# A change to a kernel

A Trainium2 kernel in raw Bass. Each change is traced through the code before it is run; then its result is given, and at the end why.

## The inputs

From the reference program:

~~~python
kernel_name = 'mk_seq_preln_d2_jaxref_r8_5cf0f2'
~~~

The reference program's inputs, by name, type and shape:

~~~text
L0_attn_x: float32 [1, 2048, 128]
L0_attn_w_qkv: float32 [384, 128]
L0_attn_w_out: float32 [128, 128]
L0_attn_gamma: float32 [128]
L0_attn_beta: float32 [128]
L0_ffn_W_r: float32 [128, 128]
L0_ffn_W_k: float32 [128, 128]
L0_ffn_W_v: float32 [128, 128]
L0_ffn_mu_r: float32 [128]
L0_ffn_mu_k: float32 [128]
L1_attn_Wq: float32 [128, 128]
L1_attn_Wk: float32 [128, 128]
L1_attn_Wv: float32 [128, 128]
L1_attn_Wp: float32 [128, 128]
L1_attn_bp: float32 [128]
L1_ffn_router_w: float32 [16, 128]
L1_ffn_correction_bias: float32 [16]
L1_ffn_gate_w: float32 [16, 128, 32]
L1_ffn_up_w: float32 [16, 128, 32]
L1_ffn_down_w: float32 [16, 32, 128]
L1_ffn_shared_gate_w: float32 [256, 128]
L1_ffn_shared_up_w: float32 [256, 128]
L1_ffn_shared_down_w: float32 [128, 256]
~~~

## The kernel

This version passes the check below. Parts that the changes do not touch are left out, as marked.

~~~python
from contextlib import ExitStack
import concourse.bass as bass
import numpy as np
from concourse import mybir
F32 = mybir.dt.float32
BF16 = mybir.dt.bfloat16
U32 = mybir.dt.uint32
ALU = mybir.AluOpType
ACT = mybir.ActivationFunctionType
AX = mybir.AxisListType
P = 128
T, C = 2048, 128
NT = T // P
H, HD = 16, 8
PAD = 16
CHUNK = 512
NC = T // CHUNK
TPC = CHUNK // P
EPS = 1e-5
HIGH, MID, LOW = range(3)
PAIRS = [(HIGH, HIGH), (HIGH, MID), (HIGH, LOW), (MID, HIGH), (MID, MID), (LOW, HIGH)]
RUNS = [[(0, 3, HIGH, 0), (3, 2, MID, 0), (5, 1, LOW, 0)], [(0, 3, HIGH, 1), (3, 2, HIGH, 1), (5, 1, HIGH, 0)]]
ROW_BIAS = HD * len(PAIRS)
ROW_MAX = ROW_BIAS + 3
ROW_PAD = ROW_MAX + 3
KR = 96
WK = PAD + T + PAD
HALF = 16
QB = P - 2 * HALF
NB = -(-T // QB)
G = 4
HG = H // G
VC = HD + 1
SECOND_HALF = (PAD + T // 2 - P) // QB + 1
MASKED = -1e30
LAST_BANKS = (4, 5, 0, 1)
E, TOPK, EG, TOPG, HE, HS = 16, 4, 4, 2, 32, 256
MT_R = E * HE // P
MT_S = HS // P
MT = MT_R + MT_S
EARLY = 14
MT_ORDER = list(range(MT_R, MT)) + list(range(MT_R))
class Count:
    def __init__(self, eng, sem, base=0):
        self.eng, self.sem, self.n = eng, sem, base
    def up(self, ins):
        ins.then_inc(self.sem, 1)
        self.n = self.n + 1
    def settle(self):
        self.eng.wait_ge(self.sem, self.n)
def build(nc, a, out):
    ctx = ExitStack()
    with ctx:
        def sb(name, shape, dt=F32):
            return ctx.enter_context(nc.sbuf_tensor(name, shape, dt))
        def sem(name):
            return ctx.enter_context(nc.semaphore(name))
        QA = sb("QA", [P, H, T], BF16)
        KA = sb("KA", [P, H, WK], BF16)
        X = sb("X", [P, NT, C])
        big = sb("big", [P, G * T])
        OT = big[:, :].rearrange("p (g n) -> p g n", g=G)
        q_parts = big[:, 0:3 * T // 2].bitcast(BF16).rearrange("p (i n) -> p i n", i=3)
        k_parts = big[:, 3 * T // 2:3 * (T + WK) // 2].bitcast(BF16).rearrange("p (i n) -> p i n", i=3)
        V = sb("V", [P, NB, H, VC])
        V1 = V[:, 0:NT, :, :]
        ring = sb("ring", [P, 8 * CHUNK + 64])
        PR = ring[:, 0:8 * CHUNK].rearrange("p (b n) -> p b n", b=8)
        XT = ring[:, 0:WK]
        xhat = ring[:, WK:WK + 2 * CHUNK].rearrange("p (b t c) -> p b t c", b=2, t=TPC)
        resid = ring[:, WK + 2 * CHUNK:WK + 4 * CHUNK].rearrange("p (b n) -> p b n", b=2)
        vflat = V[:, :, :, :].rearrange("p a b c -> p (a b c)")
        mix = vflat[:, 0:6 * CHUNK].rearrange("p (b n) -> p b n", b=6)
        On = vflat[:, 0:2 * C].rearrange("p (b c) -> p b c", b=2)
        OnT = vflat[:, 2 * C:4 * C].rearrange("p (b c) -> p b c", b=2)
        wqkv = [sb("wqkv0", [P, 3 * C]), sb("wqkv1", [P, 3 * C])]
        wo = [sb("wo0", [P, C]), sb("wo1", [P, C])]
        wmix = sb("wmix", [P, 3, C])
        vecs = sb("vecs", [P, 6])
        GAMMA, BETA, MU_R, MU_K, OM_R, OM_K = (vecs[:, i:i + 1] for i in range(6))
        ident = sb("ident", [P, P])
        identb = sb("identb", [P, P], BF16)
        maskA = sb("maskA", [P, HG, P], BF16)
        maskB = sb("maskB", [P, HG, QB], BF16)
        bp = sb("bp", [P, C])
        half = sb("half", [P, TPC])
        stats = sb("stats", [P, TPC, 6])
        mv = sb("mv", [P, NT, 2])
        rs = sb("rs", [P, NT])
        rs1 = sb("rs1", [P, NT])
        tmp4 = sb("tmp4", [P, 3, NT])
        rawmax = sb("rawmax", [P, 2, 32])
        rowmax = sb("rowmax", [P, 16])
        negres = sb("negres", [P, 16])
        mparts = sb("mparts", [P, P], BF16)
        zero16 = sb("zero16", [P, 16])
        minus_max = sb("minus_max", [P, 16])
        mrow = sb("mrow", [48, P], BF16)
        rz = sb("rz", [P, 2, H])
        qaf = QA[:, :, :].rearrange("p h n -> p (h n)").bitcast(F32)
        gate = qaf[:, 0:512]
        upw = qaf[:, 512:1024]
        down = qaf[:, 1024:1536].rearrange("p (m c) -> p m c", m=MT_R)
        sgate = qaf[:, 1536:1792]
        sup = qaf[:, 1792:2048]
        sdown = qaf[:, 2048:2304].rearrange("p (m c) -> p m c", m=MT_S)
        router = qaf[:, 2304:2320]
        cbias = qaf[:, 2320:2336]
        spread = qaf[:, 2336:2336 + 256].bitcast(BF16).rearrange("p (m n) -> p m n", m=MT_R)
        combT = qaf[:, 2600:2600 + T // 2].bitcast(BF16)
        silu = qaf[:, 3700:3700 + 2 * CHUNK].rearrange("p (b n) -> p b n", b=2)
        hid = qaf[:, 4800:4800 + 3 * MT * CHUNK].rearrange("p (b m n) -> p b m n", b=3, m=MT)
        kaf = KA[:, :, :].rearrange("p h n -> p (h n)").bitcast(F32)
        rt = kaf[:, 0:16 * NT * E].rearrange("p (b t e) -> p b t e", b=16, t=NT)
        pre = kaf[:, 10 * NT * E:16 * NT * E].rearrange("p (b t e) -> p b t e", b=3, t=NT)
        combp = kaf[:, 16 * NT * E:16 * NT * E + NT * 24].bitcast(BF16).rearrange("p (t i) -> p t i", t=NT)
        ps = ctx.enter_context(nc.psum_tensor("ps", [P, 8, CHUNK], F32))
        q_kept = nc.dram_tensor("q_kept", [3, HD, H, T], BF16).ap()
        k_kept = nc.dram_tensor("k_kept", [3, HD, H, WK], BF16).ap()
        x_d = a["x"].rearrange("(c t p) n -> c p t n", c=NC, p=P)
        out_d = out.rearrange("(c t p) n -> c p t n", c=NC, p=P)
        x_in = [sem(f"x_in{c}") for c in range(NC)]
        w_in = sem("w_in")
        w2_in = sem("w2_in")
        bp_added = sem("bp_added")
        ones_ready = sem("ones_ready")
        om_ready = sem("om_ready")
        x_ready = [None] + [sem(f"x_ready{n}") for n in (1, 2, 3)]
        stats_ready = [sem(f"stats_ready{n}") for n in range(4)]
        rstd_ready = [sem(f"rstd_ready{n}") for n in range(4)]
# ... lines 131 to 136 left out
        L = range(2)
# ... lines 138 to 148 left out
        a_made = [sem(f"a_made{n}") for n in L]
        a_read = [sem(f"a_read{n}") for n in L]
        mparts_ready = [sem(f"mparts_ready{n}") for n in L]
        mid_max = [sem(f"mid_max{n}") for n in L]
        rowmax_ready = sem("rowmax_ready")
        mt_made = [sem(f"mt_made{n}") for n in L]
        mrow_ready = [sem(f"mrow_ready{n}") for n in L]
        mrow_in = [sem(f"mrow_in{n}") for n in L]
        b_made = [sem(f"b_made{n}") for n in L]
        exp_done = [sem(f"exp_done{n}") for n in L]
        pv_done = [sem(f"pv_done{n}") for n in L]
        o_kept = [sem(f"o_kept{n}") for n in L]
        o_turned = [sem(f"o_turned{n}") for n in L]
        on_ready = [sem(f"on_ready{n}") for n in L]
        on_turned = [sem(f"on_turned{n}") for n in L]
        ont_ready = [sem(f"ont_ready{n}") for n in L]
        proj_made = [sem(f"proj_made{n}") for n in L]
        mixed = sem("mixed")
        rk_made = sem("rk_made")
        sig_ready = sem("sig_ready")
        relu_ready = sem("relu_ready")
        kact_ready = sem("kact_ready")
        vm_made = sem("vm_made")
        logits_made = sem("logits_made")
        scores_ready = sem("scores_ready")
        comb_ready = sem("comb_ready")
        comb_turned = sem("comb_turned")
        combT_ready = sem("combT_ready")
        g_made = sem("g_made")
        u_made = sem("u_made")
        silu_ready = sem("silu_ready")
        gu_ready = sem("gu_ready")
        cb_made = sem("cb_made")
        hid_ready = sem("hid_ready")
        down_made = sem("down_made")
        y_ready = sem("y_ready")
        stored = sem("stored")
        block = ctx.enter_context(nc.Block())
        def part(s, i, c):
            first = c * CHUNK + s * PAD
            return (q_parts, k_parts)[s][:, i, first:first + CHUNK]
        @block.sync
        def _(sp):
            def weight(dst, src, s=w_in):
                sp.dma_start(dst, src).then_inc(s, 16)
            sp.dma_start(X[:, 0:TPC, :], x_d[0]).then_inc(x_in[0], 16)
            weight(ident[:, :], a["ident"])
            weight(vecs[:, 0:4], a["vecs"])
            weight(wqkv[0][:, :], a["wqkv0"])
            for c in range(1, NC):
                sp.dma_start(X[:, c * TPC:(c + 1) * TPC, :], x_d[c]).then_inc(x_in[c], 16)
            weight(identb[:, :], a["identb"], w2_in)
            weight(maskA[:, :, :], a["maskA"], w2_in)
            weight(maskB[:, :, :], a["maskB"], w2_in)
            weight(wo[0][:, :], a["wo0"], w2_in)
            weight(wmix[:, :, :], a["wmix"], w2_in)
            weight(wqkv[1][:, :], a["wqkv1"], w2_in)
            weight(wo[1][:, :], a["wo1"], w2_in)
            weight(bp[:, :], a["bp_rows"], w2_in)
            def operands(n):
                if n == 1:
                    sp.wait_ge(b_made[0], NB * HG)
                    sp.wait_ge(mrow_in[0], 48 * NB)
                if n == 0:
                    sp.dma_start(QA[ROW_BIAS:ROW_BIAS + 3, :, :], a["ones"][:, :, 0:T]).then_inc(rows_in[n], 16)
                    sp.dma_start(QA[ROW_MAX:KR, :, :], a["zeros"][:, :, 0:T]).then_inc(rows_in[n], 16)
                    sp.dma_start(KA[ROW_PAD:KR, :, :], a["zeros"][0:KR - ROW_PAD]).then_inc(rows_in[n], 16)
                    sp.dma_start(KA[ROW_MAX:ROW_MAX + 3, :, :], a["ones"]).then_inc(rows_in[n], 16)
                else:
                    sp.dma_start(QA[ROW_MAX:ROW_MAX + 3, :, :], a["zeros"][0:3, :, 0:T]).then_inc(rows_in[n], 16)
                sp.dma_start(KA[ROW_BIAS:ROW_BIAS + 3, :, :], a[f"kbias{n}"]).then_inc(rows_in[n], 16)
                for c in range(NC):
                    for s in range(2):
                        sp.wait_ge(high_ready[n], 2 * c + s + 1)
                        sp.wait_ge(low_ready[n], 2 * c + s + 1)
                        first = c * CHUNK + (PAD if s and (c or n) else 0)
# ... lines 225 to 234 left out
                if n == 0:
                    return
                sp.wait_ge(parts_kept[n], 2 * NC * 16)
                for g in range(G):
# ... lines 239 to 250 left out
            def load_pair(i, half_):
                q_cols = slice(half_ * T // 2, (half_ + 1) * T // 2)
                k_cols = (slice(0, PAD + T // 2), slice(PAD + T // 2, WK))[half_]
                rows = slice(HD * i, HD * (i + 1))
                sp.dma_start(QA[rows, :, q_cols], q_kept[PAIRS[i][0], :, :, q_cols]).then_inc(qk_in[0][half_], 16)
                sp.dma_start(KA[rows, :, k_cols], k_kept[PAIRS[i][1], :, :, k_cols]).then_inc(qk_in[0][half_], 16)
            operands(0)
            for t in range(NB):
                sp.wait_ge(mrow_ready[0], t + 1)
                nq = min(QB, T - t * QB)
                for i in range(3):
                    sp.dma_start(QA[ROW_MAX + i:ROW_MAX + i + 1, :, t * QB:t * QB + nq],
                                 mrow[16 * i:16 * i + 16, 0:nq]).then_inc(mrow_in[0], 16)
                if t < len(PAIRS):
                    if t == 0:
                        sp.wait_ge(parts_kept[0], 2 * NC * 16)
                    load_pair(t, 1)
            operands(1)
            with sp.Fori(0, NC) as qc:
                for g in range(G):
                    sp.wait_ge(mrow_ready[1], qc * G + g + 1)
                    for hh in range(HG):
                        sp.dma_start(QA[ROW_MAX:ROW_MAX + 3, g * HG + hh, bass.ds(qc * CHUNK, CHUNK)],
                                     mrow[12 * hh:12 * hh + 12, :]).then_inc(mrow_in[1], 16)
            sp.wait_ge(b_made[1], NC * G * NT * HG)
            for dst, name in ((gate, "gate"), (upw, "up"), (down, "down"), (sgate, "sgate"), (sup, "sup"),
# ... lines 277 to 283 left out
        def _(pe):
            def turn_xhat(n, c, banks):
                pe.wait_ge(xhat_ready[n], c + 1)
                if c >= 2:
                    pe.wait_ge(xt_ready[n], c - 1)
                for i in range(TPC):
                    mm = pe.transpose(ps[:, banks[c % 2], i * P:(i + 1) * P], xhat[:, c % 2, i, :], ident[:, :])
                mm.then_inc(turned[n], 1)
            def qk(n, c):
                pe.wait_ge(xt_ready[2 * n], c + 1)
                for s in range(2):
                    if c >= 1:
                        pe.wait_ge(resid_ready[n], 2 * (c - 1) + s + 1)
                        pe.wait_ge(high_ready[n], 2 * (c - 1) + s + 1)
                    pe.matmul(ps[:, 2 + s, :], wqkv[n][:, s * C:(s + 1) * C],
                              XT[:, PAD + c * CHUNK:PAD + (c + 1) * CHUNK], start=True, stop=True).then_inc(qk_made[n], 1)
            def values(n, blocks):
                for b in blocks:
                    k = b // 4
                    if b % 4 == 0 and k >= 2:
                        pe.wait_ge(v_ready[n], k - 1)
                    first = b * QB if n == 0 else PAD + b * P
                    nk = min(P, WK - first)
                    mm = pe.matmul(ps[0:nk, 4 + k % 2, (b % 4) * P:(b % 4 + 1) * P], XT[:, first:first + nk],
                                   wqkv[n][:, 2 * C:3 * C], start=True, stop=True)
                    if b % 4 == 3 or b == (NB if n == 0 else NT) - 1:
                        mm.then_inc(v_made[n], 1)
            pe.wait_ge(w_in, 16 * 3)
            turn_xhat(0, 0, (0, 1))
            turn_xhat(0, 1, (0, 1))
            for c in range(NC):
                qk(0, c)
                if c + 2 < NC:
                    turn_xhat(0, c + 2, (0, 1))
            pe.wait_ge(zeroed[0], 1)
            values(0, range(NB))
            def project(n, j):
                if j < NT:
                    if j >= 2:
                        pe.wait_ge(on_ready[n], j - 1)
                    for g in range(G):
                        mm = pe.transpose(ps[:, j % 2, g * P:(g + 1) * P], OT[:, g, j * P:(j + 1) * P], ident[:, :])
                    mm.then_inc(o_turned[n], 1)
                k = j - 1
                if 0 <= k < NT:
                    pe.wait_ge(on_ready[n], k + 1)
                    if k >= 2:
                        pe.wait_ge(ont_ready[n], k - 1)
                    pe.transpose(ps[:, 2 + k % 2, 0:P], On[:, k % 2, :], ident[:, :]).then_inc(on_turned[n], 1)
                k = j - 2
                if 0 <= k < NT:
                    pe.wait_ge(ont_ready[n], k + 1)
                    if k >= 2:
                        pe.wait_ge(x_ready[2 * n + 1], k - 1)
                    pe.matmul(ps[:, 4 + k % 2, 0:P], OnT[:, k % 2, :], wo[n][:, :],
                              start=True, stop=True).then_inc(proj_made[n], 1)
            pe.wait_ge(w2_in, 16 * 8)
            pe.wait_ge(rows_in[0], 16 * 5)
            pe.wait_ge(xt_ready[0], NC)
            pe.wait_ge(low_ready[0], 2 * NC)
            pe.wait_ge(v_ready[0], -(-NB // 4))
            pe.wait_ge(zeroed[0], 2)
            def a_scores(t, g):
                nq, k = min(QB, T - t * QB), HG * t + g
                nk = min(P, WK - t * QB)
                if g == 0 and t in (0, SECOND_HALF):
                    pe.wait_ge(qk_in[0][t // SECOND_HALF], 16 * 2 * len(PAIRS))
                if k >= 2:
                    pe.wait_ge(a_read[0], k - 1)
                bank = ps[0:nq, g % 2, :].rearrange("p (h n) -> p h n", h=HG)
                pe.matmul(bank, identb[:, 0:nq], maskA[:, :, :], start=True, stop=False, skip_group_check=True)
                for hh in range(HG):
                    h = g * HG + hh
                    mm = pe.matmul(bank[:, hh, 0:nk], QA[0:KR, h, t * QB:t * QB + nq], KA[0:KR, h, t * QB:t * QB + nk],
                                   start=False, stop=True, skip_group_check=True)
                mm.then_inc(a_made[0], 1)
            def b_scores(t, g):
                nq, k = min(QB, T - t * QB), HG * t + g
                nk = min(P, WK - t * QB)
                if g == 0:
                    pe.wait_ge(mrow_in[0], 48 * (t + 1))
                if k >= 2:
                    pe.wait_ge(exp_done[0], k - 1)
                bank = ps[0:nk, 2 + g % 2, 0:HG * QB].rearrange("p (h n) -> p h n", h=HG)
                pe.matmul(bank, identb[:, 0:nk], maskB[:, :, :], start=True, stop=False, skip_group_check=True)
                for hh in range(HG):
                    h = g * HG + hh
                    mm = pe.matmul(bank[:, hh, 0:nq], KA[0:KR, h, t * QB:t * QB + nk], QA[0:KR, h, t * QB:t * QB + nq],
                                   start=False, stop=True, skip_group_check=True)
                mm.then_inc(b_made[0], 1)
            def sums(t, g):
                nq, k = min(QB, T - t * QB), HG * t + g
                nk = min(P, WK - t * QB)
                pe.wait_ge(exp_done[0], k + 1)
                if g == 0 and t >= 2:
                    pe.wait_ge(o_kept[0], t - 1)
                for hh in range(HG):
                    mm = pe.matmul(ps[32 * hh:32 * hh + VC, 4 + t % 2, g * QB:g * QB + nq], V[0:nk, t, g * HG + hh, :],
                                   PR[0:nk, g, hh * QB:hh * QB + nq], start=True, stop=True, skip_group_check=True)
                mm.then_inc(pv_done[0], 1)
            LEAD = 3
            for i in range(NB + LEAD + 1):
                for g in range(G):
                    if i < NB:
                        a_scores(i, g)
                    if g == 1 and 1 <= i <= NB:
                        pe.wait_ge(mparts_ready[0], i)
                        if i >= 2:
                            pe.wait_ge(mrow_ready[0], i - 1)
                        pe.transpose(ps[:, 6, :].bitcast(BF16)[0:48, 0:QB], mparts[0:QB, 0:48],
                                     identb[0:QB, 0:QB]).then_inc(mt_made[0], 1)
                    if LEAD <= i < NB + LEAD:
                        b_scores(i - LEAD, g)
                    k = HG * (i - LEAD) + g - 1
                    if 0 <= k < HG * NB:
                        sums(k // HG, k % HG)
            pe.wait_ge(o_kept[0], NB)
            for j in range(NT + TPC + 1):
                project(0, j)
                if j >= 8 and j % TPC == 0:
                    turn_xhat(1, j // TPC - 2, (6, 7))
            def receptance_keys(c):
                pe.wait_ge(mixed, 2 * c + 1)
                if c == 0:
                    pe.wait_ge(x_ready[1], NT)
                else:
                    pe.wait_ge(sig_ready, c)
                for i in range(TPC):
                    mm = pe.matmul(ps[:, 0, i * P:(i + 1) * P], mix[:, 0, i * P:(i + 1) * P], wmix[:, 0, :],
                                   start=True, stop=True)
                mm.then_inc(rk_made, 1)
                pe.wait_ge(mixed, 2 * c + 2)
                if c >= 1:
                    pe.wait_ge(relu_ready, c)
                pe.matmul(ps[:, 1, :], wmix[:, 1, :], mix[:, 1, :], start=True, stop=True).then_inc(rk_made, 1)
            receptance_keys(0)
            for c in range(NC + 2):
                if c < NC:
                    pe.wait_ge(kact_ready, c + 1)
                    if c >= 1:
                        pe.wait_ge(x_ready[2], c)
                    for i in range(TPC):
                        mm = pe.matmul(ps[:, 4, i * P:(i + 1) * P], mix[:, 3, i * P:(i + 1) * P], wmix[:, 2, :],
                                       start=True, stop=True)
                    mm.then_inc(vm_made, 1)
                if c + 1 < NC:
                    receptance_keys(c + 1)
# ... lines 431 to 440 left out
            def a_tile(u, g, hh, qt, half_, q0):
                n = u * 32 + hh * 8 + qt * 2 + half_
                if not isinstance(n, int) or n >= 2:
                    pe.wait_ge(a_read[1], n - 1)
                h = g * HG + hh
                for i in range(2):
                    k0 = PAD + half_ * 1024 + i * CHUNK
                    mm = pe.matmul(ps[:, 2 * half_ + i, :], QA[0:KR, h, bass.ds(q0 + qt * P, P)],
                                   KA[0:KR, h, k0:k0 + CHUNK], start=True, stop=True)
                mm.then_inc(a_made[1], 1)
            def b_tile(u, g, kt, hh, q0, last):
                n = (u * NT + kt) * HG + hh
                if last and hh >= 2 and kt == 0:
                    pe.wait_ge(a_read[1], NC * G * 32)
                elif last and kt >= 1:
                    pe.wait_ge(exp_done[1], n - 3)
                elif not isinstance(n, int) or n >= 2:
                    pe.wait_ge(exp_done[1], n - 1)
                h = g * HG + hh
                bank = LAST_BANKS[hh] if last else 4 + hh % 2
                pe.matmul(ps[:, bank, :], KA[0:KR, h, PAD + kt * P:PAD + (kt + 1) * P],
                          QA[0:KR, h, bass.ds(q0, CHUNK)], start=True, stop=True).then_inc(b_made[1], 1)
            def sum_tile(u, g, kt):
                pe.wait_ge(exp_done[1], (u * NT + kt + 1) * HG)
                if kt == 0:
                    pe.wait_ge(o_kept[1], u + 1)
                for hh in range(HG):
                    mm = pe.matmul(ps[32 * hh:32 * hh + VC, 6, :], V1[:, kt, g * HG + hh, :],
                                   PR[:, (kt % 2) * HG + hh, :], start=(kt == 0), stop=(kt == NT - 1),
                                   skip_group_check=True)
                mm.then_inc(pv_done[1], 1)
            def turn_maxima(u):
                pe.wait_ge(mparts_ready[1], u + 1)
                if not isinstance(u, int) or u >= 1:
                    pe.wait_ge(mrow_ready[1], u)
                pe.transpose(ps[:, 7, :].bitcast(BF16)[:, 0:P], mparts[:, :], identb[:, :]).then_inc(mt_made[1], 1)
            A_ALL = [(hh, qt, hf) for hh in range(HG) for qt in range(4) for hf in range(2)]
            AHEAD, TURN_AT = 8, 13
            def unit(qc, g, blocks, final=False):
                u = qc * G + g
                q0 = qc * CHUNK
                def a_next(k):
                    s = AHEAD + k
                    g2 = g + 1 + s // 32
                    over = g2 >= G
                    if final and over:
                        return
                    a_tile(u + 1 + s // 32, g2 % G, *A_ALL[s % 32], q0 + (CHUNK if over else 0))
                for kt in blocks:
# ... lines 490 to 514 left out
            unit(0, 0, range(1))
            with pe.Fori(0, NC - 1) as qc:
                unit(qc, 0, range(1, NT))
                for g in range(1, G):
                    unit(qc, g, range(NT))
                unit(qc + 1, 0, range(1), False)
            unit(NC - 1, 0, range(1, NT), True)
            for g in range(1, G):
                unit(NC - 1, g, range(NT), True)
            sum_tile(NC * G - 1, G - 1, NT - 1)
            def gate_up(c, i):
                k, m = c * MT + i, MT_ORDER[i]
                cols = XT[:, PAD + c * CHUNK:PAD + (c + 1) * CHUNK]
                wg = gate[:, m * P:(m + 1) * P] if m < MT_R else sgate[:, (m - MT_R) * P:(m - MT_R + 1) * P]
                wu = upw[:, m * P:(m + 1) * P] if m < MT_R else sup[:, (m - MT_R) * P:(m - MT_R + 1) * P]
                if k >= 2:
                    pe.wait_ge(silu_ready, k - 1)
                pe.matmul(ps[:, k % 2, :], wg, cols, start=True, stop=True).then_inc(g_made, 1)
                if k >= 2:
                    pe.wait_ge(gu_ready, k - 1)
                pe.matmul(ps[:, 2 + k % 2, :], wu, cols, start=True, stop=True).then_inc(u_made, 1)
            def comb_rows(c, m):
                k = c * MT_R + m
                if k >= 2:
                    pe.wait_ge(hid_ready, k - 1)
                pe.matmul(ps[:, 4 + 2 * (k % 2), :], spread[:, m, :], combT[:, c * CHUNK:(c + 1) * CHUNK],
                          start=True, stop=True).then_inc(cb_made, 1)
            def down_proj(c):
                pe.wait_ge(hid_ready, (c + 1) * MT_R)
# ... lines 544 to 554 left out
            def logits(tiles):
                for j in tiles:
                    mm = pe.matmul(ps[:, 5, j * E:(j + 1) * E], XT[:, PAD + j * P:PAD + (j + 1) * P], router,
                                   start=True, stop=True)
                mm.then_inc(logits_made, 1)
            pe.wait_ge(o_kept[1], NC * G + 1)
# ... lines 561 to 576 left out
            for j in range(NT):
                bank = ps[:, 6 + j // 8, :].bitcast(BF16)
                mm = pe.transpose(bank[0:48, j % 8 * P:(j % 8 + 1) * P], combp[:, j, :], identb[:, :])
            mm.then_inc(comb_turned, 1)
            pe.wait_ge(combT_ready, 2)
# ... lines 582 to 591 left out
        def _(act):
            def keep_xt(n, c, banks):
                act.wait_ge(turned[n], c + 1)
                dst = XT[:, PAD + c * CHUNK:PAD + (c + 1) * CHUNK]
                src = ps[:, banks[c % 2], :]
                if n == 0:
                    act.activation(dst, src, ACT.Identity, bias=BETA, scale=GAMMA).then_inc(xt_ready[n], 1)
                else:
                    act.activation(dst, src, ACT.Copy).then_inc(xt_ready[n], 1)
            def high_part(n, c, s):
                act.wait_ge(qk_made[n], 2 * c + s + 1)
                act.activation(part(s, HIGH, c), ps[:, 2 + s, :], ACT.Copy)\
                   .then_inc(high_ready[n], 1)
            def mid_part(n, c, s):
                act.wait_ge(resid_ready[n], 2 * c + s + 1)
                act.activation(part(s, MID, c), resid[:, s, :], ACT.Copy)\
                   .then_inc(mid_ready[n], 1)
            def split_parts(n, c):
                high_part(n, c, 0)
                high_part(n, c, 1)
                mid_part(n, c, 0)
                mid_part(n, c, 1)
            def keep_values(n, k):
                blocks = NB if n == 0 else NT
                act.wait_ge(v_made[n], k + 1)
                n4 = min(4, blocks - 4 * k)
                for b in range(4 * k, 4 * k + n4):
                    nk = min(P, WK - b * QB) if n == 0 else P
                    ins = act.activation(V[0:nk, b, :, 0:HD],
                                         ps[0:nk, 4 + k % 2, b % 4 * P:(b % 4 + 1) * P].rearrange("p (h d) -> p h d", h=H),
                                         ACT.Copy)
                ins.then_inc(v_ready[n], 1)
# ... lines 624 to 626 left out
            for c in range(NC):
# ... lines 628 to 632 left out
                mid_part(0, c, 1)
            for k in range(-(-NB // 4)):
                keep_values(0, k)
            act.wait_ge(v_made[0], -(-NB // 4))
            act.wait_ge(low_ready[0], 2 * NC)
            act.wait_ge(parts_kept[0], 2 * NC * 16)
            def exps(t, g):
                act.wait_ge(b_made[0], t * HG + g + 1)
                if not isinstance(t, int) or t >= 1:
                    act.wait_ge(pv_done[0], t * HG + g - HG + 1)
                act.activation(PR[:, g, 0:HG * QB], ps[:, 2 + g % 2, 0:HG * QB], ACT.Exp, scale=HD ** -0.5)\
                   .then_inc(exp_done[0], 1)
            def keep_sums(t, par, nq=QB):
                act.wait_ge(pv_done[0], (t + 1) * HG)
                act.activation(OT[:, :, bass.ds(t * QB, nq)],
                               ps[:, 4 + par, 0:G * QB].rearrange("p (g n) -> p g n", g=G)[:, :, 0:nq],
                               ACT.Copy).then_inc(o_kept[0], 1)
            for g in range(G):
                exps(0, g)
            with act.Fori(1, NB - 1, 2) as t:
                for d in range(2):
                    exps(t + d, 0)
# ... lines 655 to 657 left out
                    exps(t + d, 3)
            exps(NB - 1, 0)
            exps(NB - 1, 1)
            keep_sums(NB - 2, NB % 2)
            exps(NB - 1, 2)
            exps(NB - 1, 3)
            keep_sums(NB - 1, (NB - 1) % 2, T - (NB - 1) * QB)
            def turn_back(n, j):
                act.wait_ge(on_turned[n], j + 1)
                if j >= 2:
                    act.wait_ge(proj_made[n], j - 1)
                act.activation(OnT[:, j % 2, :], ps[:, 2 + j % 2, 0:P], ACT.Copy).then_inc(ont_ready[n], 1)
# ... lines 670 to 695 left out
            def exp_round(r, first=False, last=False):
                for b in range(8):
                    act.wait_ge(b_made[1], r * 8 + b + 1)
                    if b % 4 == 0 and not first:
                        act.wait_ge(pv_done[1], r * 2 + b // 4 - 1)
                    bank = LAST_BANKS[b % HG] if last else 4 + b % 2
                    act.activation(PR[:, b, :], ps[:, bank, :], ACT.Exp, scale=HD ** 0.5)\
                       .then_inc(exp_done[1], 1)
            exp_round(0, first=True)
            with act.Fori(1, (NC * G - 1) * NT // 2) as r:
                exp_round(r)
            with act.Fori((NC * G - 1) * NT // 2, NC * G * NT // 2) as r:
                exp_round(r, last=True)
            for j in range(NT + TPC + 1):
                if j < NT:
# ... lines 711 to 728 left out
        def _(v):
# ... lines 730 to 744 left out
            def normalise(n, c):
                v.wait_ge(rstd_ready[n], c + 1)
                if c >= 2:
                    v.wait_ge(turned[n], c - 1)
                for i in range(TPC):
                    t = c * TPC + i
                    ins = v.tensor_scalar(xhat[:, c % 2, i, :], X[:, t, :], mv[:, t, 0:1], rs[:, t:t + 1],
                                          ALU.subtract, ALU.mult)
                    if i < TPC - 1:
                        chain.up(ins)
                ins.then_inc(xhat_ready[n], 1)
            def left_by_high(n, c):
                for s in range(2):
                    k = 2 * c + s
                    v.wait_ge(high_ready[n], k + 1)
                    if c >= 1:
                        v.wait_ge(low_ready[n], k - 1)
                    v.tensor_tensor(resid[:, s, :], ps[:, 2 + s, :], part(s, HIGH, c), ALU.subtract).then_inc(resid_ready[n], 1)
            def left_by_mid(n, c):
                for s in range(2):
                    v.wait_ge(mid_ready[n], 2 * c + s + 1)
                    v.tensor_tensor(part(s, LOW, c), resid[:, s, :], part(s, MID, c), ALU.subtract)\
                     .then_inc(low_ready[n], 1)
            chain.up(v.memset(mparts[:, :], 0.0))
            for c in range(NC):
                v.wait_ge(x_in[c], 16)
                stat(0, c)
            v.wait_ge(w_in, 48)
            v.tensor_scalar(vecs[:, 4:6], vecs[:, 2:4], -1.0, 1.0, ALU.mult, ALU.add).then_inc(om_ready, 1)
            def norm_and_stream(c):
                normalise(0, c)
                v.wait_ge(xhat_ready[0], c + 1)
                chain.settle()
                for i in range(TPC):
                    t = c * TPC + i
                    ins = v.tensor_scalar(X[:, t, :], X[:, t, :], tmp4[:, 1, t:t + 1], tmp4[:, 2, t:t + 1],
                                          ALU.mult, ALU.add)
                    if i < TPC - 1:
                        chain.up(ins)
                ins.then_inc(resid_in_x, 1)
            norm_and_stream(0)
            norm_and_stream(1)
            for c in range(NC):
                left_by_high(0, c)
                if c + 2 < NC:
                    norm_and_stream(c + 2)
                left_by_mid(0, c)
            v.wait_ge(v_ready[0], -(-NB // 4))
            v.memset(ps[:, 4:6, :], 0.0).then_inc(zeroed[0], 1)
            def maxima(t, par, copy=True):
                for g in range(G):
                    v.wait_ge(a_made[0], t * G + g + 1)
                    v.tensor_reduce(rawmax[0:QB, par, g * HG:(g + 1) * HG],
                                    ps[0:QB, g % 2, :].rearrange("p (h n) -> p h n", h=HG), AX.X, ALU.max)\
                     .then_inc(a_read[0], 1)
                    if g == 1 and copy:
                        keep_row(t - 1)
            def keep_row(t):
                v.wait_ge(mt_made[0], t + 1)
                if not isinstance(t, int) or t >= 1:
                    v.wait_ge(mrow_in[0], t * 48)
                v.tensor_copy(mrow[:, 0:QB], ps[:, 6, :].bitcast(BF16)[0:48, 0:QB]).then_inc(mrow_ready[0], 1)
            maxima(0, 0, False)
            maxima(1, 1)
            with v.Fori(2, NB, 2) as t:
                for par in range(2):
                    maxima(t + par, par)
            keep_row(NB - 1)
            def normed(n, j):
                v.wait_ge(o_turned[n], j + 1)
                bank = ps[:, j % 2, :].rearrange("p (h n) -> p h n", h=H)
                chain.up(v.reciprocal(rz[:, j % 2, :], bank[:, :, HD]))
                chain.settle()
                if j >= 2:
                    v.wait_ge(on_turned[n], j - 1)
                v.tensor_tensor(On[:, j % 2, :].rearrange("p (h d) -> p h d", h=H), bank[:, :, 0:HD],
                                rz[:, j % 2, :].unsqueeze(2).to_broadcast([P, H, HD]), ALU.mult).then_inc(on_ready[n], 1)
            def add_proj(n, j):
                v.wait_ge(proj_made[n], j + 1)
                v.tensor_tensor(X[:, j, :], ps[:, 4 + j % 2, 0:P], X[:, j, :], ALU.add).then_inc(x_ready[2 * n + 1], 1)
            v.wait_ge(pv_done[0], HG * NB)
            chain.up(v.memset(XT[:, 0:PAD], 0.0))
            for j in range(NT + 4):
                if j < NT:
                    normed(0, j)
                if 2 <= j < NT + 2:
                    add_proj(0, j - 2)
                if j >= 5 and (j - 5) % TPC == 0:
                    stat(1, (j - 5) // TPC)
                if j >= 7 and (j - 7) % TPC == 0:
                    normalise(1, (j - 7) // TPC)
            def mix_tokens(c):
                x0 = PAD + c * CHUNK
                cur, prev = XT[:, x0:x0 + CHUNK], XT[:, x0 - 1:x0 - 1 + CHUNK]
                v.wait_ge(xt_ready[1], c + 1)
                for s, (mu, om) in enumerate(((MU_R, OM_R), (MU_K, OM_K))):
                    if c >= 1:
                        v.wait_ge(rk_made, 2 * c - 1 + s)
                    chain.up(v.tensor_scalar(mix[:, 5, :], prev, om, None, ALU.mult))
                    chain.settle()
                    v.scalar_tensor_tensor(out=mix[:, s, :], in0=cur, scalar=mu, in1=mix[:, 5, :],
                                           op0=ALU.mult, op1=ALU.add).then_inc(mixed, 1)
                    v.wait_ge(mixed, 2 * c + s + 1)
            def gate_values(c):
                v.wait_ge(sig_ready, c + 1)
                v.wait_ge(vm_made, c + 1)
                chain.up(v.tensor_tensor(mix[:, 5, :], ps[:, 4, :], mix[:, 4, :], ALU.mult))
                chain.settle()
                xc = X[:, c * TPC:(c + 1) * TPC, :].rearrange("p t c -> p (t c)")
                v.tensor_tensor(xc, mix[:, 5, :], xc, ALU.add).then_inc(x_ready[2], 1)
                v.wait_ge(x_ready[2], c + 1)
# ... lines 856 to 875 left out
            chain.settle()
            def reduce_tiles(u, par, tiles):
                for k in tiles:
                    v.wait_ge(a_made[1], u * 32 + k + 1)
                    v.tensor_reduce(rawmax[:, par, k:k + 1], ps[:, 2 * (k % 2):2 * (k % 2) + 2, :], AX.XY, ALU.max)\
                     .then_inc(a_read[1], 1)
            def unit_maxima(u, par):
                v.wait_ge(a_read[1], u * 32 + 32)
                halves = rawmax[:, par, :].rearrange("p (a b) -> p a b", b=2)
                v.tensor_reduce(rowmax[:, :], halves, AX.X, ALU.max).then_inc(rowmax_ready, 1)
            def keep_rows(u):
                v.wait_ge(mt_made[1], u + 1)
                if not isinstance(u, int) or u >= 1:
                    v.wait_ge(mrow_in[1], 16 * HG * u)
                v.tensor_copy(mrow[:, :], ps[:, 7, :].bitcast(BF16)[0:48, 0:P]).then_inc(mrow_ready[1], 1)
            def keep_unit(u, g, q0):
                v.wait_ge(pv_done[1], u * NT + NT)
                v.tensor_copy(OT[:, g, bass.ds(q0, CHUNK)], ps[:, 6, :]).then_inc(o_kept[1], 1)
            def reduce_unit(u, g, more=8):
                reduce_tiles(u + 1, (g + 1) % 2, range(10, 32))
                unit_maxima(u + 1, (g + 1) % 2)
                reduce_tiles(u + 2, g % 2, range(0, min(4, more)))
                keep_rows(u + 1)
                reduce_tiles(u + 2, g % 2, range(min(4, more), more))
# ... lines 900 to 903 left out
            reduce_tiles(1, 1, range(4, 10))
            with v.Fori(0, NC - 1) as qc:
                for g in range(G):
                    u = qc * G + g
# ... lines 908 to 931 left out
            S, SB, TOP, CMP, MASK, SEL, W, TMP = (rt[:, i] for i in range(8))
            TOP8 = TOP[:, :, 0:8]
            gv = lambda x: x.rearrange("p t (g e) -> p (t g) e", g=EG)
            GS = rt[:, 8].rearrange("p t e -> p (t e)")
            def do(ins):
                chain.up(ins)
                chain.settle()
            def small(i):
                return GS[:, 64 * i:64 * (i + 1)]
            do(v.tensor_tensor(SB, S, cbias.unsqueeze(1).to_broadcast([P, NT, E]), ALU.add))
            sb4 = gv(SB)
            t9 = rt[:, 9].rearrange("p t e -> p (t e)")
            big1, lit1 = t9[:, 0:64], t9[:, 64:128]
            big2, lit2 = t9[:, 128:192], t9[:, 192:256]
            chain.up(v.tensor_tensor(big1, sb4[:, :, 0], sb4[:, :, 1], ALU.max))
            chain.up(v.tensor_tensor(lit1, sb4[:, :, 0], sb4[:, :, 1], ALU.min))
            chain.up(v.tensor_tensor(big2, sb4[:, :, 2], sb4[:, :, 3], ALU.max))
            do(v.tensor_tensor(lit2, sb4[:, :, 2], sb4[:, :, 3], ALU.min))
            chain.up(v.tensor_tensor(small(0), big1, big2, ALU.max))
            chain.up(v.tensor_tensor(small(1), big1, big2, ALU.min))
            do(v.tensor_tensor(small(2), lit1, lit2, ALU.max))
            do(v.tensor_tensor(small(1), small(1), small(2), ALU.max))
            do(v.tensor_tensor(small(3), small(0), small(1), ALU.add))
            hidden = Count(v, gu_ready)
            def hidden_units():
                k = hidden.n
                c, m = k // MT, MT_ORDER[k % MT]
                v.wait_ge(silu_ready, k + 1)
                v.wait_ge(u_made, k + 1)
                if c >= 3 and k % MT == 0:
                    v.wait_ge(down_made, c - 2)
                hidden.up(v.tensor_tensor(hid[:, c % 3, m, :], ps[:, 2 + k % 2, :], silu[:, k % 2, :], ALU.mult))
            def add_experts(c):
                v.wait_ge(down_made, c + 1)
                xc = X[:, c * TPC:(c + 1) * TPC, :].rearrange("p t c -> p (t c)")
                v.tensor_tensor(xc, ps[:, 5 + 2 * (c % 2), :], xc, ALU.add).then_inc(y_ready, 1)
            def wins(score, n, won, cmp):
                do(v.memset(won, 0.0))
                for d in range(1, n):
                    c = cmp[:, :, 0:n - d]
                    do(v.tensor_tensor(c, score[:, :, 0:n - d], score[:, :, d:n], ALU.is_ge))
                    chain.up(v.tensor_tensor(won[:, :, 0:n - d], won[:, :, 0:n - d], c, ALU.add))
                    chain.settle()
                    chain.up(v.scalar_tensor_tensor(out=won[:, :, d:n], in0=won[:, :, d:n], scalar=1.0, in1=c,
                                                    op0=ALU.add, op1=ALU.subtract))
                    hidden_units()
                    chain.settle()
# ... lines 979 to 988 left out
            for t in range(NT):
                chain.up(v.max(TOP8[:, t, :], TMP[:, t, :]))
                if t % 4 == 3:
                    hidden_units()
# ... lines 993 to 998 left out
            wanted = small(0)[:, 0:NT]
            chain.up(v.tensor_reduce(wanted, SEL, AX.X, ALU.add))
            chain.up(v.tensor_tensor(pre[:, 1, :, E:], pre[:, 0, :, E:], pre[:, 0, :, E - 1:2 * E - 1], ALU.add))
            hidden_units()
# ... lines 1003 to 1012 left out
            sm = small(0)[:, 0:NT]
            do(v.tensor_reduce(sm, W, AX.X, ALU.add))
            do(v.tensor_scalar(sm, sm, 1e-20, None, ALU.add))
            do(v.reciprocal(small(1)[:, 0:NT], sm))
# ... lines 1017 to 1022 left out
            def weight_units(c, beside=0):
                for i in range(MT_R):
                    v.wait_ge(cb_made, c * MT_R + i + 1)
                    v.wait_ge(gu_ready, c * MT + MT_S + i + 1)
                    h = hid[:, c % 3, i, :]
                    v.tensor_tensor(h, ps[:, 4 + 2 * (i % 2), :], h, ALU.mult).then_inc(hid_ready, 1)
                    if i < beside:
                        hidden_units()
# ... lines 1031 to 1041 left out
        def _(g_):
            chain = Count(g_, pool)
            def do(ins):
                chain.up(ins)
                chain.settle()
            def rstd(n, c):
                g_.wait_ge(stats_ready[n], c + 1)
                t = slice(c * TPC, (c + 1) * TPC)
                if n:
                    do(g_.tensor_scalar(tmp4[:, 0, t], mv[:, t, 1], EPS, None, ALU.add))
                    g_.tensor_tensor(rs[:, t], tmp4[:, 0, t], half[:, :], ALU.pow).then_inc(rstd_ready[n], 1)
                    return
                do(g_.tensor_scalar(tmp4[:, 0, t], mv[:, t, 1], EPS, None, ALU.add))
                do(g_.tensor_tensor(rs1[:, t], tmp4[:, 0, t], half[:, :], ALU.pow))
                do(g_.tensor_tensor(tmp4[:, 0, t], mv[:, t, 1], rs1[:, t], ALU.mult))
                do(g_.tensor_tensor(tmp4[:, 0, t], tmp4[:, 0, t], rs1[:, t], ALU.mult))
                do(g_.tensor_scalar(tmp4[:, 0, t], tmp4[:, 0, t], EPS, None, ALU.add))
                do(g_.tensor_tensor(tmp4[:, 2, t], tmp4[:, 0, t], half[:, :], ALU.pow))
                do(g_.tensor_tensor(rs[:, t], tmp4[:, 2, t], rs1[:, t], ALU.mult))
                do(g_.tensor_scalar(tmp4[:, 1, t], rs1[:, t], 1.0, None, ALU.add))
                do(g_.tensor_tensor(tmp4[:, 2, t], mv[:, t, 0], rs1[:, t], ALU.mult))
                g_.tensor_scalar(tmp4[:, 2, t], tmp4[:, 2, t], -1.0, None, ALU.mult).then_inc(rstd_ready[n], 1)
            do(g_.memset(half[:, :], -0.5))
            chain.up(g_.memset(XT[:, 0:PAD], 0.0))
            chain.up(g_.memset(V[:, :, :, HD:VC], 1.0))
            for ends in (slice(0, PAD), slice(PAD + T, WK)):
                chain.up(g_.memset(k_parts[:, :, ends], 0.0))
            chain.settle()
            g_.memset(XT[:, PAD + T:WK], 0.0).then_inc(zeroed[0], 1)
            for c in range(NC):
                rstd(0, c)
            def split_maxima(n, u, base, top):
                chain.n = base + u * 3
                rows = QB if n == 0 else P
                minus, left, zero = (x[0:rows, :] for x in (minus_max, negres, zero16))
                if n == 0:
                    view = mparts[0:rows, 0:48].rearrange("p (i h) -> p i h", i=3)
                    g_.wait_ge(a_read[0], u * G + G)
                else:
                    view = mparts[:, 0:48].rearrange("p (h i q) -> p i h q", h=HG, i=3)
                    g_.wait_ge(rowmax_ready, u + 1)
                do(g_.tensor_tensor(minus, zero, top, ALU.subtract))
                if not isinstance(u, int) or u >= 1:
                    g_.wait_ge(mt_made[n], u)
                if n == 1:
                    minus, left, zero = (x.rearrange("p (h q) -> p h q", h=HG) for x in (minus, left, zero))
                do(g_.tensor_tensor(view[:, HIGH], minus, zero, ALU.add))
                do(g_.tensor_tensor(left, minus, view[:, HIGH], ALU.subtract))
                g_.tensor_tensor(view[:, MID], left, zero, ALU.add).then_inc(mid_max[n], 1)
                g_.wait_ge(mid_max[n], u + 1)
                g_.tensor_tensor(view[:, LOW], left, view[:, MID], ALU.subtract).then_inc(mparts_ready[n], 1)
            do(g_.memset(zero16[:, :], 0.0))
            base = chain.n
            split_maxima(0, 0, base, rawmax[0:QB, 0, 0:H])
            split_maxima(0, 1, base, rawmax[0:QB, 1, 0:H])
            with g_.Fori(2, NB, 2) as t:
                for par in range(2):
                    split_maxima(0, t + par, base, rawmax[0:QB, par, 0:H])
            chain.n = base + 3 * NB
            for c in range(NC):
                rstd(1, c)
            for c in range(NC):
                rstd(2, c)
            g_.wait_ge(x_ready[2], NC)
            g_.memset(V1[:, :, :, HD:VC], 1.0).then_inc(ones_ready, 1)
            g_.wait_ge(xhat_ready[2], NC)
            g_.wait_ge(w2_in, 16 * 8)
            g_.tensor_tensor(X[:, :, :], X[:, :, :], bp[:, :].unsqueeze(1).to_broadcast([P, NT, C]), ALU.add)\
              .then_inc(bp_added, 1)
            base = chain.n
            split_maxima(1, 0, base, rowmax[:, :])
            with g_.Fori(1, NC * G) as u:
                split_maxima(1, u, base, rowmax[:, :])
            chain.n = base + 3 * NC * G
            for c in range(NC):
                rstd(3, c)
    return nc
def parts_of(x):
    bf = mybir.dt.np(BF16)
    left, got = np.asarray(x, np.float64), []
    for _ in range(3):
        p = left.astype(np.float32).astype(bf)
        got.append(p)
        left = left - p.astype(np.float64)
    return np.stack(got)
def constants():
    bf = mybir.dt.np(BF16)
    k = {}
    k["ident"] = np.eye(P, dtype=np.float32)
    k["identb"] = np.eye(P, dtype=np.float32).astype(bf)
    q, key = np.arange(QB)[:, None], np.arange(P)[None, :]
    mask = np.where((key - q >= 0) & (key - q <= 2 * HALF), 0.0, MASKED).astype(np.float32)
    k["maskA"] = np.repeat(np.pad(mask, ((0, P - QB), (0, 0)))[:, None, :], HG, 1).astype(bf)
    k["maskB"] = np.repeat(mask.T[:, None, :], HG, 1).astype(bf)
    k["ones"] = np.ones((3, H, WK), np.float32).astype(bf)
# ... lines 1137 to 1150 left out
    k["spread"] = spread.astype(bf)
    return k
def kernel(**inputs):
    import numpy as _np
    import concourse.bacc as _bacc
    from concourse import mybir as _mybir
    from concourse.bass_utils import run_bass_kernel_spmd as _run
    f = {n: _np.asarray(x) for n, x in inputs.items()}
    arrays = constants()
# ... lines 1160 to 1178 left out
    for name, v in arrays.items():
        v = _np.ascontiguousarray(v)
        given[f"in_{name}"] = v
        aps[name] = nc.dram_tensor(f"in_{name}", v.shape, _mybir.dt.from_np(v.dtype), kind="ExternalInput").ap()
    out = nc.dram_tensor("out", (T, C), _mybir.dt.from_np(_np.dtype("float32")), kind="ExternalOutput").ap()
    build(nc, aps, out)
    r = _run(nc, [given], core_ids=[0])
    return r.results[0]["out"].reshape(1, T, C)
~~~

## The check

Each version is built for the chip and then run in the instruction-level simulator with its race detector on. The run must end, and the outputs must be finite and agree with the reference within bounds. A version can fail by a data race, a semaphore race, a deadlock, NaN or inf, wrong values, a read of memory that it has not written, or a refusal by the build. The simulator fills memory that was never written with NaN and refuses most reads of bytes that still belong to an earlier tile. The race detector takes semaphore waits and drains, with what follows from them, as order. Queue order serves between TensorE's matmuls and transposes, except in the row-tile case below; on another engine it does not order a compute instruction's write after an earlier compute instruction's read, whatever the distance. It also counts as data races, when nothing orders them, two engines on one PSUM bank and 32-partition quadrant, reads included; two matmuls from different row tiles of one tiling mode into one bank and quadrant; and two Pool instructions in which different Q7 cores both read or both write the same 16 partitions, the cores being counted from each operand's start partition. A wait on an engine's compute instruction covers its earlier compute instructions. Most reads of SBUF or PSUM bytes last written under another tensor's name are refused, padding included.

## Change 1, to the kernel above

~~~diff
--- before.py
+++ after.py
@@ -33,6 +33,7 @@
 VC = HD + 1
 SECOND_HALF = (PAD + T // 2 - P) // QB + 1
 MASKED = -1e30
+A_BANKS = (0, 1, 6, 7)
 LAST_BANKS = (4, 5, 0, 1)
 E, TOPK, EG, TOPG, HE, HS = 16, 4, 4, 2, 32, 256
 MT_R = E * HE // P
@@ -184,6 +185,8 @@
         y_ready = sem("y_ready")
         stored = sem("stored")
         block = ctx.enter_context(nc.Block())
+        def turned_maxima(t):
+            return ps[:, 4 + t % 2, G * QB:].bitcast(BF16)[0:48, 0:QB]
         def part(s, i, c):
             first = c * CHUNK + s * PAD
             return (q_parts, k_parts)[s][:, i, first:first + CHUNK]
@@ -348,9 +351,9 @@
                 nk = min(P, WK - t * QB)
                 if g == 0 and t in (0, SECOND_HALF):
                     pe.wait_ge(qk_in[0][t // SECOND_HALF], 16 * 2 * len(PAIRS))
-                if k >= 2:
-                    pe.wait_ge(a_read[0], k - 1)
-                bank = ps[0:nq, g % 2, :].rearrange("p (h n) -> p h n", h=HG)
+                if k >= 4:
+                    pe.wait_ge(a_read[0], k - 3)
+                bank = ps[0:nq, A_BANKS[g], :].rearrange("p (h n) -> p h n", h=HG)
                 pe.matmul(bank, identb[:, 0:nq], maskA[:, :, :], start=True, stop=False, skip_group_check=True)
                 for hh in range(HG):
                     h = g * HG + hh
@@ -390,7 +393,7 @@
                         pe.wait_ge(mparts_ready[0], i)
                         if i >= 2:
                             pe.wait_ge(mrow_ready[0], i - 1)
-                        pe.transpose(ps[:, 6, :].bitcast(BF16)[0:48, 0:QB], mparts[0:QB, 0:48],
+                        pe.transpose(turned_maxima(i - 1), mparts[0:QB, 0:48],
                                      identb[0:QB, 0:QB]).then_inc(mt_made[0], 1)
                     if LEAD <= i < NB + LEAD:
                         b_scores(i - LEAD, g)
@@ -795,21 +798,21 @@
                 for g in range(G):
                     v.wait_ge(a_made[0], t * G + g + 1)
                     v.tensor_reduce(rawmax[0:QB, par, g * HG:(g + 1) * HG],
-                                    ps[0:QB, g % 2, :].rearrange("p (h n) -> p h n", h=HG), AX.X, ALU.max)\
+                                    ps[0:QB, A_BANKS[g], :].rearrange("p (h n) -> p h n", h=HG), AX.X, ALU.max)\
                      .then_inc(a_read[0], 1)
                     if g == 1 and copy:
-                        keep_row(t - 1)
-            def keep_row(t):
+                        keep_row(t - 1, 1 - par)
+            def keep_row(t, par):
                 v.wait_ge(mt_made[0], t + 1)
                 if not isinstance(t, int) or t >= 1:
                     v.wait_ge(mrow_in[0], t * 48)
-                v.tensor_copy(mrow[:, 0:QB], ps[:, 6, :].bitcast(BF16)[0:48, 0:QB]).then_inc(mrow_ready[0], 1)
+                v.tensor_copy(mrow[:, 0:QB], turned_maxima(par)).then_inc(mrow_ready[0], 1)
             maxima(0, 0, False)
             maxima(1, 1)
             with v.Fori(2, NB, 2) as t:
                 for par in range(2):
                     maxima(t + par, par)
-            keep_row(NB - 1)
+            keep_row(NB - 1, (NB - 1) % 2)
             def normed(n, j):
                 v.wait_ge(o_turned[n], j + 1)
                 bank = ps[:, j % 2, :].rearrange("p (h n) -> p h n", h=H)
~~~

### Trace

1. Hunks in order.
   - `A_BANKS = (0, 1, 6, 7)`: a new table of PSUM banks.
   - `turned_maxima(t)`: a view of bank `4 + t % 2`, fp32 columns 384 on, as bf16, partitions 0-47, 96 bf16 columns.
   - `a_scores`: bank `A_BANKS[g]`; the wait becomes `a_read[0] >= k - 3` for `k >= 4`.
   - PE transpose of maxima: from bank 6 to `turned_maxima(i - 1)`, in bank 4 or 5.
   - `maxima`: `tensor_reduce` reads `A_BANKS[g]`, and `keep_row` gets a parity.
   - `keep_row`: reads `turned_maxima(par)`; the final call passes `(NB - 1) % 2`.

2. Constants. QB = 128 - 32 = 96, NB = ceil(2048/96) = 22, G = HG = 4. `G * QB` = 384, so the view starts 1536 bytes into its 2 KiB bank. The remaining 128 fp32 words give 256 bf16, of which 96 are used, that is fp32 columns 384 to 431. It fits the bank, starts on a word boundary, and has unit step and an even count, as the Trainium skill's PSUM page asks for a 2-byte transpose. The operands are bf16 as before. The form is legal.

3. `a_scores` rotation. Do four banks with `a_read[0] >= k - 3` protect each bank? Tile (t, g) has k = 4t + g, and the same bank was last used by k - 4. The reduce of k - 4 brings `a_read[0]` to k - 3. For t = 1, g = 0, k = 4 waits for 1, the reduce of (0, 0). For t = 21, g = 3, k = 87 waits for 84, the reduce of k = 83. The reducer reads `A_BANKS[g]` with the same g, so each reuse is fenced.

4. Are banks 6 and 7 free around this phase? Before it, the printed layer 0 code uses banks 0-1 for `turn_xhat`, 2-3 for `qk`, 4-5 for `values`. After it, `turn_xhat(1, ..., (6, 7))` waits `xhat_ready[1]`, which the vector engine raises in `normalise(1, ...)`, after every `maxima` call in its program. The same engine's completion covers its earlier reads, so the later use of 6 and 7 is ordered.

5. Parities. In the loop t starts at 2 and steps by 2, so `maxima(t + par, par)` calls `keep_row(t + par - 1, 1 - par)`. For t = 2, par = 0, row 1 is read from bank 5, and the transpose of row 1 at i = 2 writes bank 4 + 1 = 5. For par = 1, row 2 is read from bank 4. `maxima(1, 1)` reads row 0 from bank 4; the last row, 21, comes from bank 5. Writer and reader agree.

6. Could the shared bank corrupt the sums' data? `sums` writes columns `g*QB:g*QB + nq`, at most up to 383, with `start=True, stop=True`; the transposed block lies at 384-431. A transpose clears the bank's has_written bits, but nothing accumulates across instructions in these banks, so the values survive.

7. Which sums share a bank with which transpose? In PE iteration i at g = 1 the order is `a_scores(i, 1)`, transpose of row i - 1, `b_scores(i - 3, 1)`, then `sums` with k = 4(i - 3) + 0, that is `sums(i - 3, 0)`. The transpose uses bank 4 + (i - 1) % 2 and the sums use 4 + (i - 3) % 2, which is the same bank for every i from 3 on. At i = 3 both use bank 4; at i = 12 both use 5; at i = 22 both use 5.

8. Does the transpose collide with ScalarE's `keep_sums` of that bank? The last earlier sums there are for tile i - 5. The printed tail runs `exps(., 1)`, `keep_sums` of the previous tile, `exps(., 2)`; the loop's lines 655-657 are left out and are not relied on beyond that pattern. If it holds, `keep_sums(i - 5)` precedes `exps(i - 4, 2)`, and `sums(i - 4, 2)` in iteration i - 1 waits `exp_done[0]` for that exp. The transpose in iteration i then comes after that read, so this pair closes on the pattern.

9. Does VectorE's `keep_row(i - 1)` collide with the PE's sums? The reader is `v.tensor_copy(mrow[:, 0:QB], turned_maxima(par))`, partitions 0-47, so quadrants 0 and 1. It starts once `mt_made[0]` reaches i. The writer `sums(i - 3, 0)` writes `ps[32 * hh:32 * hh + VC, 4 + t % 2, ...]`; hh = 0 and 1 fall in quadrants 0 and 1 of the same bank. The columns differ, but the check counts bank and quadrant, and the Trainium skill's PSUM page says that a matmul write against a VectorE read there raises a collision even at disjoint columns.

10. What could order that pair? For i = 3, the copy is `keep_row(2)` and the writer `sums(0, 0)`.
   - `pe.wait_ge(exp_done[0], k + 1)` waits for 1: `exps(0, 0)`, which follows `b_scores(0, 0)`, which waited `mrow_in[0] >= 48`. That covers `keep_row(0)` only.
   - `o_kept[0]` is waited only for t >= 2, and it gives progress of ScalarE on old tiles.
   - `mrow_ready[0] >= i - 1` before the transpose is 2, which covers `keep_row(1)`. The wait covering `keep_row(2)` comes at i = 4.
   - `a_scores(3, 1)`, k = 13, waits `a_read[0] >= 10`, the reduce of (2, 1). `keep_row(2)` is issued after the reduce of (3, 1), the 14th. In iteration 3 the largest wait, at g = 3, is 12; at i = 4, g = 1 it is 14, which still does not cover the copy, and g = 2 waits 15, the first to do so.
   So `sums(0, 0)`, `sums(0, 1)` and `sums(0, 2)` all issue with no order against the copy.

11. Could the copy instead be ordered after those sums? `keep_row` waits only `mt_made[0]` and `mrow_in[0] >= t * 48`; the transpose that raises `mt_made[0]` precedes the sums in PE order. No edge runs that way. A middle trip, i = 12, repeats it: `keep_row(11)` and `sums(9, 0)` are both in bank 5, while the PE has waited only `mrow_ready[0] >= 11`, which is `keep_row(10)`. The last, i = 22, sets `keep_row(21)` against `sums(19, 0)` in bank 5.

12. Deadlock, briefly: `a_scores` waits are weaker than before, and the transpose's own waits are unchanged. No cycle is added.

13. Weighing. The bank rotation, parity, legality and data placement close. Co-locating the transposed maxima with the sums leaves VectorE's copy and TensorE's sums in one bank and quadrants 0-1 with no wait between them, on every tile from i = 3. The forecast is a data race by PSUM bank conflict, met before any wrong value is compared.

Verdict before the run: it fails with a data race (chance of passing: 4 in 100).

### Result

The version failed with a data race.

~~~text
PsumBankConflict: PSUM bank conflict (core 0): DVE READ(ps) and the earlier PE WRITE(ps) both use PSUM bank 4, partitions 0-31, and nothing orders them: the earlier instruction is PE instruction #130 and engine DVE is only synchronized with PE instructions through #124.
Prior Instruction I-601 :  PE Matmult wait:S[exp_done0]>=1 out=[dt.float32@ps_set+2048:[[4096, 9], [1, 96]]] in=[dt.float32@ring_set:[[4160, 128], [1, 96]], dt.float32@V_set:[[3168, 128], [1, 9]]] start_tensor_calc=True stop_tensor_calc=True tile_size=(128, 32) tile_position=(0, 0) 
Current Instruction I-7532 : DVE TensorCopy wait:S[mrow_in0]>=R[DVE_tmp_7529] out=[dt.bfloat16@mrow_set:[[128, 48], [1, 96]]] in=[dt.bfloat16@ps_set+4864:[[8192, 48], [1, 96]]]  update:S[mrow_ready0]++1
~~~

## Trying a fix

Steps 9 and 10 found it: PE #130 is `sums(0, 0)` in bank 4 and the copy is `keep_row(2)`, `keep_row` being synchronized only through #124. The repair must make each tile's first sums wait for that iteration's copy, `mrow_ready[0] >= t + 3`, capped at NB.

~~~diff
--- before.py
+++ after.py
@@ -379,4 +379,6 @@
                 nk = min(P, WK - t * QB)
                 pe.wait_ge(exp_done[0], k + 1)
+                if g == 0:
+                    pe.wait_ge(mrow_ready[0], min(t + 3, NB))
                 if g == 0 and t >= 2:
                     pe.wait_ge(o_kept[0], t - 1)
~~~

All four sums of tile t now follow `keep_row(t + 2)`, and through `pv_done[0]` so does `keep_sums(t)`. The copy needs only reduces, DMAs and a transpose already issued, so no cycle appears; the cap keeps the last waits at 22. What remains is the older ScalarE read against the transpose: it likely closes through `exps(t, 3)`, although lines 655 to 657 are left out. Chance of passing: 88 in 100.

The patched version passed the check.

The run confirms that the wait orders the copy before the sums in their shared bank. It does so in the check only, the patched version not having been run on a chip. The patch cures the fault and keeps the four score banks and the shared placement. It gives up the copy's overlap with those sums, the ones in quadrants 2 and 3 included, which needed no wait.

"The repair must" is too strong: a separate bank for the maxima would also do, at the price of one of the four score banks, since all eight banks are in use in this phase. "that iteration's copy" and "follow `keep_row(t + 2)`" fail for tiles 20 and 21, whose wait is for `keep_row(21)`. "it likely closes through `exps(t, 3)`" names the wrong tile for `keep_sums(t)`: that read waits for all four sums of tile t, so it comes after `exps(t, 3)`. By the pattern of the printed tail it comes before `exps(t + 1, 2)`, for which `sums(t + 1, 2)` waits in iteration t + 4, ahead of the transpose in iteration t + 5. For the tiles of the loop this still rests on the left-out lines 655 to 657.

## Why change 1 failed

The deciding rule is bank × quadrant, not address, disjoint columns included; the check applies it and the Trainium skill's PSUM page states it. Before the change the transposed maxima had bank 6 to themselves in this phase.

A chip would be harmed if the two accesses overlapped in time: the page gives `PSUM_COLLISION`, status 1004, and mostly wrong read data. Not run.

The trace in hindsight. The forecast was right, and for the reported cause. Steps 9 and 10 decided it.

Step 10 can be extended by one call: `sums(0, 3)` issues at i = 4, g = 0, where `a_scores` has waited only for 13. That is before the wait `mrow_ready[0] >= 3` at g = 1, so all four sums of tile 0 are unordered against the copy.

Step 8 rested on left-out lines and said so. The first result left that pair open; the patched version kept its placement, and its run reported no conflict there.

To carry over. When a PSUM result moves into spare columns of a bank that another engine's traffic uses, list every access by bank and 32-partition quadrant. For any two accesses there by different engines, reads included, find what orders one before the other, in either direction.
